# A change to a kernel

A Trainium2 kernel in Tile for eight cores. Each change is traced through the code before it is run; then its result is given, and at the end why.

## The inputs

From the reference program:

~~~python
kernel_name = 'mk_hybrid_d1_jaxref_r8_a6402f'
~~~

The reference program's inputs, by name, type and shape, before any split over the cores:

~~~text
L0_attn_a_x: bfloat16 [16, 512, 128]
L0_attn_a_w_in: bfloat16 [384, 128]
L0_attn_a_b_in: bfloat16 [384]
L0_attn_a_w_out: bfloat16 [128, 128]
L0_attn_a_b_out: bfloat16 [128]
L0_attn_b_Wqkv: bfloat16 [384, 128]
L0_attn_b_Wo: bfloat16 [128, 128]
L0_attn_b_log_xi: bfloat16 [16]
L0_attn_b_pi_gate_logit: bfloat16 [16]
L0_attn_b_e_gate_logit: bfloat16 [16]
L0_ffn_gate_w: bfloat16 [16, 128]
L0_ffn_Wg: bfloat16 [16, 256, 128]
L0_ffn_Wu: bfloat16 [16, 256, 128]
L0_ffn_Wd: bfloat16 [16, 128, 256]
L0_ffn_Ws_g: bfloat16 [256, 128]
L0_ffn_Ws_u: bfloat16 [256, 128]
L0_ffn_Ws_d: bfloat16 [128, 256]
~~~

## The kernel

This version passes the check below.

~~~python
import math
import numpy as np
import concourse.bass as bass
import concourse.tile as tile
from concourse import mybir
F32 = mybir.dt.float32
BF = mybir.dt.bfloat16
HF = mybir.dt.float16
I32 = mybir.dt.int32
AF = mybir.ActivationFunctionType
OP = mybir.AluOpType
AX = mybir.AxisListType
NB = 2
H = 16
RS8 = 1.0 / math.sqrt(8.0)
NEG = -30000.0
BOUND = 60.0
MAGIC = 12582912.0
def input_shard_spec():
    return {"L0_attn_a_x": (("core_a", "core_b", "hbm"), None, None)}
def _consts():
    p = np.arange(128)
    ident = np.eye(128, dtype=np.float32)
    tri = (p[:, None] <= p[None, :]).astype(np.float32)
    ones = np.ones((128, 128), np.float32)
    mk = np.where(p[:, None] > p[None, :], NEG, 0.0).astype(np.float32)
    q64 = np.arange(64)
    mka = np.where((p[:, None] % 64) > q64[None, :], NEG, 0.0)
    mqa = np.where(q64[None, :] > (p[:, None] % 64), NEG, 0.0)
    iota1 = np.broadcast_to((np.arange(64) + 1.0)[None, :], (128, 64))
    ind = np.zeros((128, 512), np.float32)
    ind[0, 0::4] = 1.0
    cb = np.concatenate([ident, tri, ones, mk, mk.T, mka, mqa, iota1, ind], axis=1)
    tok = (np.arange(4)[None, :] * 128 + p[:, None]).astype(np.float32)
    kfrac = np.arange(0, 8, 2, dtype=np.float32) / np.float32(8)
    invf = (np.float32(math.pi) ** (np.float32(1.0) - kfrac)).astype(np.float32)
    th1 = (tok[:, :, None] * invf[None, None, :]).astype(np.float32)
    posc = tok - 256.0
    cf = np.concatenate([ident, th1.reshape(128, 16), posc, np.full((128, 4), -0.5, np.float32), ones], axis=1)
    return cb.astype(np.float16), cf.astype(np.float32)
def kernel(tc, ins, outs):
    nc = tc.nc
    V, A, G, T, S = nc.vector, nc.scalar, nc.gpsimd, nc.tensor, nc.sync
    out = outs[0]
    cb_np, cf_np = _consts()
    cb_d = nc.inline_tensor(cb_np, name="cbf")
    cf_d = nc.inline_tensor(cf_np, name="cfp")
    from contextlib import ExitStack
    es = ExitStack()
    with es:
        cp = es.enter_context(tc.tile_pool(name="cp", bufs=1))
        wp = es.enter_context(tc.tile_pool(name="wp", bufs=2))
        pp = es.enter_context(tc.tile_pool(name="pp", bufs=2, space=bass.MemoryType.PSUM))
        def PW(name="W"):
            return pp.tile([128, 512], F32, name="pw", tag="W", bufs=2)
        def PWB():
            return pp.tile([128, 1024], HF, name="pwb", tag="W", bufs=2)
        def PSB():
            return pp.tile([128, 2048], HF, name="psb", tag="S", bufs=3)
        def both(g0, g1, lead):
            for _ in range(lead):
                next(g0)
                yield
            live = [g0, g1]
            while live:
                for g in list(live):
                    try:
                        next(g)
                        yield
                    except StopIteration:
                        live.remove(g)
        def PS2():
            return pp.tile([128, 2, 512], F32, name="ps2", tag="S", bufs=3)
        def after(inst, dep):
            cls = mybir.DependencyClass.NoSync if inst.ins.engine == dep.ins.engine else mybir.DependencyClass.Sync
            tc.add_manual_dep(inst.ins, dep.ins.name, mybir.DependencyInfo(cls, mybir.DependencyReason.DATA),
                              reason="order")
            return inst
        mark = {}
        PX = ins["L0_attn_a_x"]
        xs_all = cp.tile([128, NB, 128], BF, name="xs")
        S.dma_start(out=xs_all[:], in_=PX[:, :, :].rearrange("b (p r) d -> p b r d", r=4)[:, :, 0, :])
        xs = [xs_all[:, b:b + 1, :] for b in range(NB)]
        cf = cp.tile([128, cf_np.shape[1]], F32, name="cf")
        S.dma_start(out=cf[:], in_=cf_d[:, :])
        winT = cp.tile([128, 1, 384], BF, name="winT")
        S.dma_start_transpose(out=winT[:], in_=ins["L0_attn_a_w_in"][:, :])
        binb = cp.tile([128, 384], BF, name="binb")
        S.dma_start(out=binb[:], in_=ins["L0_attn_a_b_in"][:].unsqueeze(0).to_broadcast([128, 384]))
        cb = cp.tile([128, cb_np.shape[1]], HF, name="cb")
        S.dma_start(out=cb[:], in_=cb_d[:, :])
        gv = cp.tile([128, 3, 16], BF, name="gv")
        for i, nm in enumerate(["L0_attn_b_pi_gate_logit", "L0_attn_b_e_gate_logit", "L0_attn_b_log_xi"]):
            S.dma_start(out=gv[:, i, :], in_=ins[nm][:].unsqueeze(0).to_broadcast([128, 16]))
        woaT = cp.tile([128, 1, 128], BF, name="woaT")
        S.dma_start_transpose(out=woaT[:], in_=ins["L0_attn_a_w_out"][:, :])
        bout = cp.tile([1, 128], BF, name="bout")
        S.dma_start(out=bout[:], in_=ins["L0_attn_a_b_out"][:].unsqueeze(0))
        xb_all = cp.tile([128, NB, 4, 128], BF, name="xb")
        S.dma_start(out=xb_all[:], in_=PX[:, :, :].rearrange("b (j p) d -> p b j d", p=128))
        xb = [xb_all[:, b] for b in range(NB)]
        gwT = cp.tile([128, 1, 16], BF, name="gwT")
        S.dma_start_transpose(out=gwT[:], in_=ins["L0_ffn_gate_w"][:, :])
        wqkvT = cp.tile([128, 1, 384], BF, name="wqkvT")
        S.dma_start_transpose(out=wqkvT[:], in_=ins["L0_attn_b_Wqkv"][:, :])
        wobT = cp.tile([128, 1, 128], BF, name="wobT")
        S.dma_start_transpose(out=wobT[:], in_=ins["L0_attn_b_Wo"][:, :])
        wsg = cp.tile([128, 1, 256], BF, name="wsg")
        S.dma_start_transpose(out=wsg[:], in_=ins["L0_ffn_Ws_g"][:, :])
        wsu = cp.tile([128, 1, 256], BF, name="wsu")
        S.dma_start_transpose(out=wsu[:], in_=ins["L0_ffn_Ws_u"][:, :])
        wsd = cp.tile([128, 2, 128], BF, name="wsd")
        S.dma_start_transpose(out=wsd[:], in_=ins["L0_ffn_Ws_d"][:, :])
        wgT = cp.tile([128, 1, 4096], BF, name="wgT")
        S.dma_start_transpose(out=wgT[:], in_=ins["L0_ffn_Wg"][:, :, :].rearrange("e f d -> (e f) d"))
        wuT = cp.tile([128, 1, 4096], BF, name="wuT")
        S.dma_start_transpose(out=wuT[:], in_=ins["L0_ffn_Wu"][:, :, :].rearrange("e f d -> (e f) d"))
        wdT = cp.tile([128, 2, 2048], BF, name="wdT")
        S.dma_start_transpose(out=wdT[:], in_=ins["L0_ffn_Wd"][:, :, :].rearrange("e d f -> (e d) f"))
        o = 0
        def take(w):
            nonlocal o
            r = cb[:, o:o + w]
            o += w
            return r
        ident = take(128)
        tri = take(128)
        ones = take(128)
        mk_kq = take(128)
        mk_qk = take(128)
        mka = take(64)
        mqa = take(64)
        iota1 = take(64).rearrange("p (s t) -> p s t", t=2).unsqueeze(1).to_broadcast([128, 16, 32, 2])
        ind = take(512)
        identf = cf[:, 0:128]
        th1 = cf[:, 128:144].rearrange("p (j f) -> p j f", f=4)
        posc = cf[:, 144:148]
        mhalf = cf[:, 148:152]
        onesf = cf[:, 152:280]
        zeros = cp.tile([1, 288], HF, name="zeros")
        G.memset(zeros[:], 0.0)
        QK, VA = [], []
        for b in range(NB):
            t = cp.tile([128, 4, 2, 16, 32], HF, name=f"QK{b}")
            QK.append(t)
            v = cp.tile([128, 4, 16, 9], HF, name=f"VA{b}")
            VA.append(v)
        win32 = cp.tile([128, 384], F32, name="win32")
        G.tensor_copy(win32[:], winT[:, 0, :])
        def layernorm(x, nb, outb, out32=None, act=()):
            st = wp.tile([128, 4, 6], F32, name="st")
            mv = wp.tile([128, 4, 2], F32, name="mv")
            for j in range(nb):
                V.bn_stats(st[:, j, :], x[:, j, :])
            for j in range(nb):
                V.bn_aggr(mv[:, j, :], st[:, j, :])
            ve = wp.tile([128, 4], F32, name="ve")
            V.tensor_scalar(ve[:, 0:nb], mv[:, 0:nb, 1], 1e-5, None, op0=OP.add)
            rs = wp.tile([128, 4], F32, name="rs")
            G.tensor_tensor(rs[:, 0:nb], ve[:, 0:nb], mhalf[:, 0:nb], op=OP.pow)
            dst = out32 if out32 is not None else outb
            if act:
                nm = wp.tile([128, 4], F32, name="lnm")
                V.scalar_tensor_tensor(nm[:, 0:nb], mv[:, 0:nb, 0], -1.0, rs[:, 0:nb], op0=OP.mult, op1=OP.mult)
            for j in range(nb):
                if j in act:
                    A.activation(out=dst[:, j, :], in_=x[:, j, :], func=AF.Identity, scale=rs[:, j:j + 1],
                                 bias=nm[:, j:j + 1])
                else:
                    V.tensor_scalar(dst[:, j, :], x[:, j, :], mv[:, j, 0:1], rs[:, j:j + 1],
                                    op0=OP.subtract, op1=OP.mult)
            if out32 is not None and outb is not None:
                G.tensor_copy(outb[:, 0:nb, :], out32[:, 0:nb, :])
        def attn_a(b):
            xn = wp.tile([128, 1, 128], F32, name="xna")
            layernorm(xs[b], 1, None, xn)
            pt = PW()
            T.transpose(pt[:, 0:128], xn[:, 0, :], identf)
            yield
            xnT = wp.tile([128, 128], F32, name="xnaT")
            V.tensor_copy(xnT[:], pt[:, 0:128])
            pq = PW()
            T.matmul(pq[:, 0:384], xnT[:], win32[:], start=True, stop=True)
            yield
            qkv = wp.tile([128, 48, 8], F32, name="qkva")
            V.tensor_tensor(qkv[:].rearrange("p h d -> p (h d)"), pq[:, 0:384], binb[:], op=OP.add)
            qk = wp.tile([128, 32, 32], HF, name="qka")
            V.memset(qk[:].rearrange("p h r -> p (h r)"), 0.0)
            G.memset(qk[:, 16:32, 24:25], 1.0)
            V.tensor_copy(qk[:, :, 0:8], qkv[:, 0:32, :])
            V.tensor_tensor(qk[:, 0:16, 8:16], qkv[:, 0:16, :], qk[:, 0:16, 0:8], op=OP.subtract)
            V.tensor_tensor(qk[:, 16:32, 16:24], qkv[:, 16:32, :], qk[:, 16:32, 0:8], op=OP.subtract)
            G.tensor_copy(qk[:, 0:16, 16:24], qk[:, 0:16, 0:8])
            G.tensor_copy(qk[:, 16:32, 8:16], qk[:, 16:32, 0:8])
            va = wp.tile([128, 16, 17], HF, name="vaa")
            G.memset(va[:, :, 16:17], 1.0)
            V.tensor_copy(va[:, :, 0:8], qkv[:, 32:48, :])
            V.tensor_tensor(va[:, :, 8:16], qkv[:, 32:48, :], va[:, :, 0:8], op=OP.subtract)
            yield
            ptq = PWB()
            for g in range(8):
                T.transpose(ptq[:, 128 * g:128 * g + 128], qk[:, 4 * g:4 * g + 4, :], ident)
            qkT = wp.tile([128, 8, 128], HF, name="qkaT")
            mark["qkT"] = V.tensor_copy(qkT[:], ptq[:].rearrange("p (a b) -> p a b", b=128))
            def QT(h, sg_):
                return qkT[32 * (h % 4):32 * (h % 4) + 24, h // 4, 64 * sg_:64 * sg_ + 64]
            def KT(h, sg_):
                return qkT[32 * (h % 4):32 * (h % 4) + 24, 4 + h // 4, 64 * sg_:64 * sg_ + 64]
            mx = wp.tile([128, 4, 4], F32, name="mxa")
            for t2 in range(2):
                yield
                s1 = PS2()
                s1v = s1[:, :, 0:256].rearrange("p a (g k) -> p a g k", k=64)
                for g in range(4):
                    for a in range(2):
                        h = 4 * g + 2 * t2 + a
                        for sg_ in range(2):
                            T.matmul(s1v[64 * sg_:64 * sg_ + 64, a, g, :], QT(h, sg_), KT(h, sg_), start=(g == 0),
                                     stop=False, skip_group_check=True)
                for a in range(2):
                    T.matmul(s1v[:, a], ident, mqa.unsqueeze(1).to_broadcast([128, 4, 64]), start=False, stop=True,
                             skip_group_check=True)
                V.tensor_reduce(out=mx[:, 2 * t2:2 * t2 + 2, :], in_=s1v, axis=AX.X, op=OP.max)
            V.tensor_scalar(qk[:, 0:16, 24].rearrange("p (g a) -> p a g", a=4), mx[:], -1.0, None, op0=OP.mult)
            yield
            ptq2 = PWB()
            for g in range(4):
                T.transpose(ptq2[:, 128 * g:128 * g + 128], qk[:, 4 * g:4 * g + 4, :], ident)
            qT2 = wp.tile([128, 4, 128], HF, name="qaT2")
            V.tensor_copy(qT2[:], ptq2[:, 0:512].rearrange("p (a b) -> p a b", b=128))
            pT = wp.tile([128, 4, 4, 64], HF, name="pTa")
            for t2 in range(2):
                yield
                s2 = PS2()
                s2v = s2[:, :, 0:256].rearrange("p a (g k) -> p a g k", k=64)
                for g in range(4):
                    for a in range(2):
                        r0 = 32 * (2 * t2 + a)
                        for sg_ in range(2):
                            sl = slice(64 * sg_, 64 * sg_ + 64)
                            T.matmul(s2v[sl, a, g, :], qkT[r0:r0 + 25, 4 + g, sl], qT2[r0:r0 + 25, g, sl],
                                     start=(g == 0), stop=False, skip_group_check=True)
                for a in range(2):
                    T.matmul(s2v[:, a], ident, mka.unsqueeze(1).to_broadcast([128, 4, 64]), start=False, stop=True,
                             skip_group_check=True)
                mark["pTa"] = A.activation(out=pT[:, 2 * t2:2 * t2 + 2], in_=s2v, func=AF.Exp, scale=RS8)
            yield
            po = PW()
            pov = po[:, 0:272].rearrange("p (h d) -> p h d", d=17)
            for h in range(H):
                for sg_ in range(2):
                    sl = slice(64 * sg_, 64 * sg_ + 64)
                    T.matmul(pov[sl, h, :], pT[sl, h % 4, h // 4, :], va[sl, h, :], start=True, stop=True,
                             skip_group_check=True)
            rc = wp.tile([128, 16], F32, name="rca")
            mark["pv"] = V.reciprocal(rc[:], pov[:, :, 16])
            ol = wp.tile([128, 16, 8], F32, name="ola")
            V.tensor_copy(ol[:], pov[:, :, 8:16])
            on = wp.tile([128, 16, 8], F32, name="ona")
            V.tensor_tensor(on[:], pov[:, :, 0:8], ol[:], op=OP.add)
            V.tensor_tensor(on[:], on[:], rc[:].unsqueeze(2).to_broadcast([128, 16, 8]), op=OP.mult)
            yield
            pot = PW()
            T.transpose(pot[:, 0:128], on[:].rearrange("p h d -> p (h d)"), identf)
            oT = wp.tile([128, 2, 128, 4], HF, name="oTa")
            V.memset(oT[:].rearrange("p a s r -> p (a s r)"), 0.0)
            V.tensor_copy(oT[:, 0, :, 0], pot[:, 0:128])
            V.tensor_tensor(oT[:, 1, :, 0], pot[:, 0:128], oT[:, 0, :, 0], op=OP.subtract)
            oTf = oT[:].rearrange("p a s r -> p a (s r)")
            pr = PW()
            for j in range(4):
                js = slice(128 * j, 128 * j + 128)
                T.matmul(pr[:, js], oTf[:, 0, js], woaT[:, 0, :], start=True, stop=False)
                T.matmul(pr[:, js], oTf[:, 1, js], woaT[:, 0, :], start=False, stop=False)
                T.matmul(pr[:, js], ind[0:1, js], bout[:], start=False, stop=True)
            y = wp.tile([128, 4, 128], F32, name="x1", tag=f"x1_{b}", bufs=1)
            V.tensor_tensor(y[:], pr[:].rearrange("p (j d) -> p j d", d=128), xb[b], op=OP.add)
            x1[b] = y
        def head_tiles():
            hd = {"sc": wp.tile([128, 2, 4, 16], F32, name="sc", bufs=1),
                  "scb": wp.tile([128, 2, 4, 16], HF, name="scb", bufs=1)}
            for b in range(NB):
                hd["hb", b] = wp.tile([128, 4, 128], HF, name="hb")
                hd["hT", b] = wp.tile([128, 512], HF, name="hT")
            return hd
        def head(b, x, hd):
            h32 = wp.tile([128, 4, 128], F32, name="h32", bufs=2)
            layernorm(x, 4, hd["hb", b], h32, act=(2, 3))
            yield
            pt = PW()
            for j in range(4):
                T.transpose(pt[:, 128 * j:128 * j + 128], h32[:, j, :], identf)
            hT32 = wp.tile([128, 512], F32, name="hT32", bufs=1)
            A.copy(hT32[:], pt[:])
            V.tensor_copy(hd["hT", b][:], pt[:])
            yield
            pl = PW()
            lg = pl[:, 0:64].rearrange("p (j e) -> p j e", e=16)
            for j in range(4):
                T.matmul(lg[:, j, :], hT32[:, 128 * j:128 * j + 128], gw32[:], start=True, stop=True,
                         skip_group_check=True)
            yield
            mx = wp.tile([128, 4], F32, name="mxg")
            V.tensor_reduce(out=mx[:], in_=lg, axis=AX.X, op=OP.max)
            lm = wp.tile([128, 4, 16], F32, name="lm")
            V.tensor_tensor(lm[:], lg, mx[:].unsqueeze(2).to_broadcast([128, 4, 16]), op=OP.subtract)
            ex = wp.tile([128, 4, 16], F32, name="ex")
            hd["exi"] = A.activation(out=ex[:], in_=lm[:], func=AF.Exp)
            yield
            sm = wp.tile([128, 4], F32, name="smg")
            V.tensor_reduce(out=sm[:], in_=ex[:], axis=AX.X, op=OP.add)
            rc = wp.tile([128, 4], F32, name="rcg")
            V.reciprocal(rc[:], sm[:])
            sl = slice(2 * b, 2 * b + 2)
            V.tensor_tensor(hd["sc"][:, :, sl, :], ex[:].rearrange("p (q r) e -> p r q e", r=2),
                            rc[:].rearrange("p (q r) -> p r q", r=2).unsqueeze(3).to_broadcast([128, 2, 2, 16]),
                            op=OP.mult)
            mark["soft"] = G.tensor_copy(hd["scb"][:, :, sl, :], hd["sc"][:, :, sl, :])
        def ffn(xin, li, hd, ys=None):
            x16, hs, xg, wsl, selT, sel, eo = [{} for _ in range(7)]
            hT = [hd["hT", b] for b in range(NB)]
            hb = [hd["hb", b] for b in range(NB)]
            sc, scb, exi = hd["sc"], hd["scb"], hd["exi"]
            if li == 1:
                for b in range(NB):
                    x16[b] = wp.tile([128, 4, 128], HF, name="x16")
                    after(G.tensor_copy(x16[b][:], xin[b][:]), mark["soft"])
            ps = PW()
            for par in range(2):
                sct = T.transpose(ps[0:64, 128 * par:128 * par + 128], sc[:, par].rearrange("p a e -> p (a e)"), identf)
            scT = wp.tile([64, 256], F32, name="scT", bufs=1)
            V.tensor_copy(scT[:], ps[0:64, 0:256])
            top = wp.tile([64, 64], F32, name="top", bufs=1)
            wk = wp.tile([64, 256], F32, name="wk", bufs=1)
            def shared(b, f):
                gu = PS2()
                after(T.matmul(gu[:, 0, :], wsg[:, 0, 128 * f:128 * f + 128], hT[b][:], start=True, stop=True), sct)
                T.matmul(gu[:, 1, :], wsu[:, 0, 128 * f:128 * f + 128], hT[b][:], start=True, stop=True)
                gl = wp.tile([128, 512], HF, name="gls")
                after(A.activation(out=gl[:], in_=gu[:, 0, :], func=AF.Gelu), exi)
                if f == 0:
                    hs[b] = wp.tile([128, 2, 512], HF, name="hs")
                V.tensor_tensor(hs[b][:, f, :], gl[:], gu[:, 1, :], op=OP.mult)
            cur = scT
            for r in range(8):
                V.max(top[:, 8 * r:8 * r + 8], cur[:])
                if r < 7:
                    V.match_replace(wk[:], top[:, 8 * r:8 * r + 8], cur[:], -1e30)
                    cur = wk
                if r % 2 == 0:
                    shared(r // 4, (r // 2) % 2)
                yield
            tsw = wp.tile([64, 64], F32, name="tsw", bufs=1)
            V.stream_shuffle(tsw[:], top[:], [(i + 16) % 32 for i in range(32)])
            tm = wp.tile([64, 64], F32, name="tm", bufs=1)
            V.tensor_tensor(tm[:], top[:], tsw[:, ::-1], op=OP.max)
            thr = wp.tile([64, 1], F32, name="thr")
            V.tensor_reduce(out=thr[:], in_=tm[:], axis=AX.X, op=OP.min)
            msk = wp.tile([64, 256], HF, name="msk", bufs=1)
            V.tensor_scalar(msk[:], scT[:], thr[:], None, op0=OP.is_ge)
            yield
            pm = PWB()
            for par in range(2):
                T.transpose(pm[:, 64 * par:64 * par + 64], msk[:, 128 * par:128 * par + 128], ident[0:64, 0:64])
            mt = wp.tile([128, 4, 2, 16], HF, name="mt")
            V.tensor_copy(mt[:].rearrange("p q r e -> p r q e"),
                          pm[:, 0:128].rearrange("p (r q e) -> p r q e", r=2, e=16))
            mtv = mt[:].rearrange("p (b a) r e -> p b (a r) e", b=2)
            pc = PW()
            pos = pc[:, 0:128].rearrange("p (b j e) -> p b j e", b=2, e=16)
            for i in range(3):
                T.matmul(pos[:, :, i + 1:4, :], ones, mtv[:, :, i:i + 1, :].to_broadcast([128, 2, 3 - i, 16]),
                         start=(i == 0), stop=False, skip_group_check=True)
            T.matmul(pc[:, 0:128], tri, mt[:].rearrange("p q r e -> p (q r e)"), start=False, stop=True,
                     skip_group_check=True)
            pmk = wp.tile([128, 8, 16, 2], HF, name="pmk", bufs=1)
            V.tensor_tensor(pmk[:], pc[:, 0:128].rearrange("p (j e) -> p j e", e=16).unsqueeze(3)
                            .to_broadcast([128, 8, 16, 2]),
                            mt[:].rearrange("p q r e -> p (q r) e").unsqueeze(3).to_broadcast([128, 8, 16, 2]),
                            op=OP.mult)
            yield
            for b in range(NB):
                sel[b] = wp.tile([128, 4, 16, 64], HF, name="sel")
                selT[b] = wp.tile([128, 8, 512], HF, name="selT")
                for j in range(4):
                    V.tensor_tensor(sel[b][:, j].rearrange("p e (s t) -> p e s t", t=2), iota1,
                                      pmk[:, 4 * b + j].unsqueeze(2).to_broadcast([128, 16, 32, 2]), op=OP.is_equal)
                    S.dma_start_transpose(out=selT[b][:, :, 128 * j:128 * j + 128],
                                          in_=sel[b][:, j].rearrange("p e s -> p (e s)"))
                    yield
            for b in range(NB):
                sf = sel[b][:].rearrange("p j e s -> p j (e s)")
                xg[b] = wp.tile([128, 16, 64], HF, name="xg")
                pg2 = PS2()
                for n in range(2):
                    pg = pg2[:, n, :]
                    for j in range(4):
                        T.matmul(pg, hb[b][:, j, :], sf[:, j, 512 * n:512 * n + 512], start=(j == 0), stop=(j == 3))
                    A.copy(xg[b][:, 8 * n:8 * n + 8, :].rearrange("p e s -> p (e s)"), pg)
                    yield
                pwt = PW()
                wv = pwt[:, 0:16].rearrange("p (q e) -> p q e", e=2)
                for q in range(8):
                    for j in range(4):
                        T.matmul(wv[:, q, :], sf[:, j, 128 * q:128 * q + 128],
                                 scb[:, j % 2, 2 * b + j // 2, 2 * q:2 * q + 2], start=(j == 0), stop=(j == 3),
                                 skip_group_check=True)
                wsl[b] = wp.tile([128, 8], F32, name="wsl")
                V.tensor_copy(wsl[b][0:64, :], wv[0:64, :, 0])
                V.tensor_copy(wsl[b][64:128, :], wv[64:128, :, 1])
                yield
            mark["selT"] = selT
            bk = [ffn_back(b, xin[b], li, None if ys is None else ys[b], x16, hs[b], xg[b], wsl[b], selT[b])
                  for b in range(NB)]
            yield from both(bk[0], bk[1], 5 if li == 1 else 1)
        def ffn_back(b, x, li, y, x16, hs, xg, wsl, selT):
            if li == 1:
                x16 = x16[b]
            eo = wp.tile([128, 8, 128], HF, name="eo")
            for e4 in range(4):
                yield
                gu = PS2()
                g4 = gu[:, 0, :].rearrange("p (e f s) -> p e f s", f=2, s=64)
                u4 = gu[:, 1, :].rearrange("p (e f s) -> p e f s", f=2, s=64)
                for ee in range(4):
                    e = 4 * e4 + ee
                    for f in range(2):
                        c0 = e * 256 + f * 128
                        T.matmul(g4[:, ee, f, :], wgT[:, 0, c0:c0 + 128], xg[:, e, :], start=True, stop=True,
                                 skip_group_check=True)
                        T.matmul(u4[:, ee, f, :], wuT[:, 0, c0:c0 + 128], xg[:, e, :], start=True, stop=True,
                                 skip_group_check=True)
                gl = wp.tile([128, 512], HF, name="gle")
                A.activation(out=gl[:], in_=gu[:, 0, :], func=AF.Gelu)
                he = wp.tile([128, 4, 2, 64], HF, name="he")
                V.tensor_tensor(he[:].rearrange("p e f s -> p (e f s)"), gl[:], gu[:, 1, :], op=OP.mult)
                pe_ = PW()
                for ee in range(4):
                    e = 4 * e4 + ee
                    sl = slice(64 * (ee % 2), 64 * (ee % 2) + 64)
                    for f in range(2):
                        T.matmul(pe_[sl, 128 * (ee // 2):128 * (ee // 2) + 128], he[:, ee, f, :],
                                 wdT[:, f, 128 * e:128 * e + 128], start=(f == 0), stop=(f == 1),
                                 skip_group_check=True)
                V.tensor_tensor(eo[:, 2 * e4:2 * e4 + 2, :], pe_[:, 0:256].rearrange("p (q d) -> p q d", d=128),
                                wsl[:, 2 * e4:2 * e4 + 2].unsqueeze(2).to_broadcast([128, 2, 128]), op=OP.mult)
            yield
            po = PW()
            for j in range(4):
                js = slice(128 * j, 128 * j + 128)
                tk = js if li == 0 else slice(j, 512, 4)
                if li == 1:
                    for jj in range(4):
                        T.matmul(po[32 * jj:32 * jj + 32, js], ident[:, j:128:4], x16[:, jj, :], start=True, stop=False,
                                 skip_group_check=True)
                for f in range(2):
                    T.matmul(po[:, js], hs[:, f, tk], wsd[:, f, :], start=(f == 0 and li == 0), stop=False,
                             skip_group_check=True)
                for q in range(8):
                    T.matmul(po[:, js], selT[:, q, tk], eo[:, q, :], start=False, stop=(q == 7),
                             skip_group_check=True)
            if li == 0:
                y = wp.tile([128, 4, 128], F32, name="xf", tag=f"xf{li}_{b}", bufs=1)
                V.tensor_tensor(y[:], po[:].rearrange("p (j d) -> p j d", d=128), x[:], op=OP.add)
                x2[b] = y
            else:
                yf = y[:].rearrange("p j d -> p (j d)")
                V.tensor_copy(yf[:, 0:256], po[:, 0:256])
                A.copy(yf[:, 256:512], po[:, 256:512])
        def make_qT(b, qT, c):
            for g2 in range(2):
                ptb = PWB()
                for gg in range(2):
                    for j in range(4):
                        T.transpose(ptb[:, 512 * gg + 128 * j:512 * gg + 128 * j + 128],
                                    QK[b][:, j, c, 8 * g2 + 4 * gg:8 * g2 + 4 * gg + 4, :], ident)
                t = wp.tile([128, 2, 512], HF, name="qkT", tag=f"qkT{c}{g2}")
                V.tensor_copy(t[:].rearrange("p c t -> p (c t)"), ptb[:])
                for gg in range(2):
                    qT[c, 2 * g2 + gg] = t[:, gg, :]
        def attn_b(b, x):
            xn = wp.tile([128, 4, 128], HF, name="xnb", tag="hb")
            layernorm(x, 4, xn)
            pt = PWB()
            for j in range(4):
                T.transpose(pt[:, 128 * j:128 * j + 128], xn[:, j, :], ident)
            yield
            xnT = wp.tile([128, 512], HF, name="xnbT")
            V.tensor_copy(xnT[:], pt[:, 0:512])
            qk, va = QK[b], VA[b]
            n2 = wp.tile([128, 4, 2, 16], F32, name="n2")
            tcv = tcos[:].rearrange("p (j g) -> p j g", j=4)
            tsv = tsin[:].rearrange("p (j g) t -> p j g t", j=4)
            for j in range(4):
                yield
                pq = PW()
                T.matmul(pq[:, 0:384], xnT[:, 128 * j:128 * j + 128], wqkvT[:, 0, :], start=True, stop=True)
                sq = wp.tile([128, 32, 8], F32, name="sq")
                A.activation(out=sq[:].rearrange("p h d -> p (h d)"), in_=pq[:, 0:256], func=AF.Square)
                V.tensor_reduce(out=n2[:, j].rearrange("p c h -> p (c h)"), in_=sq[:], axis=AX.X, op=OP.add)
                t1 = wp.tile([128, 2, 64, 2], F32, name="t1")
                t2 = wp.tile([128, 2, 64, 2], F32, name="t2")
                for c in range(2):
                    pv = pq[:, 128 * c:128 * c + 128].rearrange("p (g t) -> p g t", t=2)
                    V.tensor_tensor(t1[:, c], pv, tcv[:, j, :].unsqueeze(2).to_broadcast([128, 64, 2]), op=OP.mult)
                    V.tensor_tensor(t2[:, c], pv[:, :, ::-1], tsv[:, j], op=OP.mult)
                G.tensor_tensor(qk[:, j, :, :, 0:8],
                                t1[:].rearrange("p c (h f) t -> p c h (f t)", h=16),
                                t2[:].rearrange("p c (h f) t -> p c h (f t)", h=16), op=OP.add)
                A.copy(va[:, j, :, 0:8], pq[:, 256:384].rearrange("p (h d) -> p h d", d=8))
            yield
            qT = {}
            make_qT(b, qT, 1)
            yield
            n1 = wp.tile([128, 16], F32, name="n1")
            V.tensor_reduce(out=n1[:], in_=n2[:, :, 1, :].rearrange("p j h -> p h j"), axis=AX.X, op=OP.max)
            pn = PW()
            T.transpose(pn[0:16, 0:128], n1[:], identf)
            km = wp.tile([16, 1], F32, name="km")
            V.tensor_reduce(out=km[:], in_=pn[0:16, 0:128], axis=AX.X, op=OP.max)
            dg = wp.tile([16, 16], F32, name="dg")
            V.tensor_scalar(dg[:], identf[0:16, 0:16], km[:], None, op0=OP.mult)
            pf = PW()
            T.matmul(pf[:, 0:16], onesf[0:16, :], dg[:], start=True, stop=True)
            qk2 = wp.tile([128, 4, 16], F32, name="qk2")
            V.tensor_tensor(qk2[:], n2[:, :, 0, :], pf[:, 0:16].unsqueeze(1).to_broadcast([128, 4, 16]), op=OP.mult)
            bd = BOUND * math.sqrt(8.0)
            V.tensor_scalar(qk2[:], qk2[:], -0.5 / bd, 0.5 * bd, op0=OP.mult, op1=OP.add)
            V.scalar_tensor_tensor(qk2[:], qk2[:], 0.0, esh[:].unsqueeze(1).to_broadcast([128, 4, 16]),
                                   op0=OP.min, op1=OP.add)
            V.tensor_scalar(qk[:, :, 0, :, 12], qk2[:], -60000.0, None, op0=OP.max)
            yield
            make_qT(b, qT, 0)
            yield "qT"
            on = wp.tile([128, 4, 16, 8], HF, name="onb")
            rmin = wp.tile([128, 2], F32, name="rmin")
            for hf in range(2):
                po = pp.tile([128, 4, 8, 9], F32, name="po", tag="W", bufs=2)
                T.matmul(po[:], zeros[0:1, 0:128], zeros[0:1, 0:288], start=True, stop=False, skip_group_check=True)
                for hp in range(4):
                    for kbs in ((0,), (1,), (2, 3)):
                        yield
                        ps = PS2()
                        offs = {}
                        n = 0
                        for kb in kbs:
                            offs[kb] = n
                            n += 512 - 128 * kb
                        for kb in kbs:
                            c0 = offs[kb]
                            w = 512 - 128 * kb
                            for i in range(2):
                                h = 8 * hf + 2 * hp + i
                                r0 = 32 * (h % 4)
                                T.matmul(ps[:, i, c0:c0 + w], qT[1, h // 4][r0:r0 + 32, 128 * kb:128 * kb + 128],
                                         qT[0, h // 4][r0:r0 + 32, 128 * kb:512], start=True, stop=True,
                                         skip_group_check=True)
                        pT = wp.tile([128, 2, 512], BF, name="pTb", bufs=4)
                        A.activation(out=pT[:, :, 0:n], in_=ps[:, :, 0:n], func=AF.Exp, scale=RS8)
                        if len(kbs) == 1:
                            dg_ = pT[:, :, 0:128]
                            V.tensor_tensor(dg_, dg_, trib[:].unsqueeze(1).to_broadcast([128, 2, 128]), op=OP.mult)
                        else:
                            dg_ = pT[:].rearrange("p i (a c) -> p i a c", a=2)[:, :, :, 0:128]
                            V.tensor_tensor(dg_, dg_, trib[:].unsqueeze(1).unsqueeze(1)
                                            .to_broadcast([128, 2, 2, 128]), op=OP.mult)
                        for i in range(2):
                            h = 8 * hf + 2 * hp + i
                            for kb in kbs:
                                for qb in range(kb, 4):
                                    c0 = offs[kb] + 128 * (qb - kb)
                                    T.matmul(po[:, qb, h % 8, :], pT[:, i, c0:c0 + 128], va[:, kb, h, :],
                                             start=False, stop=(kb == qb), skip_group_check=True)
                V.tensor_reduce(out=rmin[:, hf:hf + 1], in_=po[:, :, :, 8], axis=AX.XY, op=OP.min)
                rc = wp.tile([128, 4, 8], F32, name="rcb")
                V.reciprocal(rc[:], po[:, :, :, 8])
                for j in range(4):
                    V.tensor_tensor(on[:, j, 8 * hf:8 * hf + 8, :], po[:, j, :, 0:8],
                                    rc[:, j, :].unsqueeze(2).to_broadcast([128, 8, 8]), op=OP.mult)
            yield
            V.tensor_scalar(bad[:, 2 * b:2 * b + 2], rmin[:], 1e-27, None, op0=OP.is_lt)
            x3[b] = wp.tile([128, 4, 128], F32, name="x3", tag=f"x1_{b}", bufs=1)
            out_b(b, x, on, x3[b])
        def out_b(b, x, on, y):
            ptb = PWB()
            for j in range(4):
                T.transpose(ptb[:, 128 * j:128 * j + 128], on[:, j].rearrange("p h d -> p (h d)"), ident)
            oT = wp.tile([128, 512], HF, name="oTb")
            V.tensor_copy(oT[:], ptb[:, 0:512])
            pr = PW()
            for j in range(4):
                js = slice(128 * j, 128 * j + 128)
                T.matmul(pr[:, js], oT[:, js], wobT[:, 0, :], start=True, stop=True)
            V.tensor_tensor(y[:], pr[:].rearrange("p (j d) -> p j d", d=128), x[:], op=OP.add)
        def attn_b_slow(b, x, y):
            qT = {}
            make_qT(b, qT, 1)
            make_qT(b, qT, 0)
            va = VA[b]
            on = wp.tile([128, 4, 16, 8], HF, name="onb")
            for h in range(H):
                r0 = 32 * (h % 4)
                st = [PS2(), PS2()]
                sv = [st[0][:, 0, 0:128], st[0][:, 1, 0:256], st[1][:, 0, 0:384], st[1][:, 1, 0:512]]
                mx = wp.tile([128, 4], F32, name="mxs")
                for qb in range(4):
                    nk = 128 * (qb + 1)
                    T.matmul(sv[qb][:, nk - 128:nk], ident, mk_qk, start=True, stop=False, skip_group_check=True)
                    T.matmul(sv[qb], qT[0, h // 4][r0:r0 + 12, 128 * qb:128 * qb + 128],
                             qT[1, h // 4][r0:r0 + 12, 0:nk], start=False, stop=True, skip_group_check=True)
                    V.tensor_reduce(out=mx[:, qb:qb + 1], in_=sv[qb], axis=AX.X, op=OP.max)
                nm = wp.tile([128, 4], F32, name="nms")
                V.tensor_scalar(nm[:], mx[:], -RS8, None, op0=OP.mult)
                po = PW()
                pov = po[:, 0:36].rearrange("p (q d) -> p q d", d=9)
                for qb in range(4):
                    nk = 128 * (qb + 1)
                    pe_ = wp.tile([128, 512], HF, name="pes", tag="gls")
                    A.activation(out=pe_[:, 0:nk], in_=sv[qb], func=AF.Exp, scale=RS8, bias=nm[:, qb:qb + 1])
                    ptb = PWB()
                    for kb in range(qb + 1):
                        T.transpose(ptb[:, 128 * kb:128 * kb + 128], pe_[:, 128 * kb:128 * kb + 128], ident)
                    pts = wp.tile([128, 512], HF, name="pts", tag="gle")
                    A.copy(pts[:, 0:nk], ptb[:, 0:nk])
                    for kb in range(qb + 1):
                        T.matmul(pov[:, qb, :], pts[:, 128 * kb:128 * kb + 128], va[:, kb, h, :],
                                 start=(kb == 0), stop=(kb == qb), skip_group_check=True)
                rc = wp.tile([128, 4], F32, name="rcs")
                V.reciprocal(rc[:], pov[:, :, 8])
                V.tensor_tensor(on[:, :, h, :], pov[:, :, 0:8], rc[:].unsqueeze(2).to_broadcast([128, 4, 8]),
                                op=OP.mult)
            out_b(b, x, on, y)
        def part(g, mark=None):
            for m in g:
                if mark is not None and m == mark:
                    return
                yield
        def drive(*ps):
            live = [[g, 0, n] for g, n in ps]
            while live:
                q = min(live, key=lambda t: t[1] / t[2])
                try:
                    next(q[0])
                    q[1] += 1
                except StopIteration:
                    live.remove(q)
        x1, x2, x3, x4 = [None] * 2, [None] * 2, [None] * 2, [None] * 2
        drive((attn_a(0), 10), (attn_a(1), 10))
        ge = cp.tile([128, 3, 16], F32, name="ge")
        after(A.activation(out=ge[:], in_=gv[:], func=AF.Exp, scale=-1.0), mark["qkT"])
        sg = cp.tile([128, 2, 16], F32, name="sg")
        V.tensor_scalar(sg[:], ge[:, 0:2, :], 1.0, None, op0=OP.add)
        sgr = cp.tile([128, 2, 16], F32, name="sgr")
        V.reciprocal(sgr[:], sg[:])
        cdec = cp.tile([128, 16], F32, name="cdec")
        V.tensor_tensor(cdec[:], sgr[:, 1, :], ge[:, 2, :], op=OP.mult)
        V.tensor_scalar(cdec[:], cdec[:], math.sqrt(8.0), None, op0=OP.mult)
        chi = cp.tile([128, 16], HF, name="chi")
        V.tensor_copy(chi[:], cdec[:])
        clo = cp.tile([128, 16], HF, name="clo")
        V.tensor_tensor(clo[:], cdec[:], chi[:], op=OP.subtract)
        esh = cp.tile([128, 16], F32, name="esh")
        V.tensor_scalar(esh[:], cdec[:], -127.0, 25.0 * math.sqrt(8.0), op0=OP.mult, op1=OP.add)
        V.tensor_scalar(esh[:], esh[:], 0.0, None, op0=OP.min)
        gw32 = cp.tile([128, 16], F32, name="gw32")
        after(G.tensor_copy(gw32[:], gwT[:, 0, :]), mark["qkT"])
        th = cp.tile([128, 4, 16, 4], F32, name="th")
        for j in range(4):
            V.tensor_tensor(th[:, j], th1[:, j, :].unsqueeze(1).to_broadcast([128, 16, 4]),
                            sgr[:, 0, :].unsqueeze(2).to_broadcast([128, 16, 4]), op=OP.mult)
        thf = th[:].rearrange("p j h f -> p (j h f)")
        nn = cp.tile([128, 256], F32, name="nn")
        V.tensor_scalar(nn[:], thf, 1.0 / (2 * math.pi), MAGIC, op0=OP.mult, op1=OP.add)
        V.tensor_scalar(nn[:], nn[:], MAGIC, None, op0=OP.subtract)
        rr = cp.tile([128, 256], F32, name="rr")
        V.scalar_tensor_tensor(rr[:], nn[:], -6.28125, thf, op0=OP.mult, op1=OP.add)
        V.scalar_tensor_tensor(rr[:], nn[:], -(2 * math.pi - 6.28125), rr[:], op0=OP.mult, op1=OP.add)
        V.tensor_scalar(rr[:], rr[:], 3.1415925, -3.1415925, op0=OP.min, op1=OP.max)
        ra = cp.tile([128, 256], F32, name="ra")
        V.scalar_tensor_tensor(ra[:], rr[:], -1.0, rr[:], op0=OP.mult, op1=OP.min)
        V.tensor_scalar(ra[:], ra[:], math.pi / 2, None, op0=OP.add)
        tcos = cp.tile([128, 256], F32, name="tcos")
        after(A.activation(out=tcos[:], in_=ra[:], func=AF.Sin), mark["pTa"])
        tsin = cp.tile([128, 256, 2], F32, name="tsin")
        after(A.activation(out=tsin[:, :, 1], in_=rr[:], func=AF.Sin), mark["pTa"])
        V.tensor_scalar(tsin[:, :, 0], tsin[:, :, 1], -1.0, None, op0=OP.mult)
        def aug(b):
            t = QK[b]
            after(G.memset(t[:].rearrange("p j c h r -> p (j c h r)"), 0.0), mark["soft"])
            G.memset(VA[b][:], 1.0)
            for r, src in ((8, chi), (9, clo)):
                G.tensor_copy(t[:, :, 0, :, r], src[:].unsqueeze(1).to_broadcast([128, 4, 16]))
                G.tensor_scalar(t[:, :, 1, :, r + 2], src[:].unsqueeze(1).to_broadcast([128, 4, 16]), -1.0, None,
                                op0=OP.mult)
                G.tensor_copy(t[:, :, 0, :, r + 2], posc.unsqueeze(2).to_broadcast([128, 4, 16]))
                G.tensor_copy(t[:, :, 1, :, r], posc.unsqueeze(2).to_broadcast([128, 4, 16]))
            G.memset(t[:, :, 1, :, 12], 1.0)
        bad = cp.tile([128, 4], F32, name="bad")
        trib = cp.tile([128, 128], BF, name="trib")
        after(G.tensor_copy(trib[:], tri), mark["pv"])
        for b in range(NB):
            x4[b] = cp.tile([128, 4, 128], BF, name=f"x4_{b}")
        hd0 = head_tiles()
        drive((head(0, x1[0], hd0), 1), (head(1, x1[1], hd0), 1.2))
        for b in range(NB):
            aug(b)
        drive((ffn(x1, 0, hd0), 1))
        b0, b1 = attn_b(0, x2[0]), attn_b(1, x2[1])
        drive((part(b0, "qT"), 8))
        drive((b0, 25), (part(b1, "qT"), 16))
        hd1 = head_tiles()
        drive((b1, 25), (head(0, x3[0], hd1), 12))
        pb = PW()
        T.matmul(pb[0:1, 0:4], onesf[:, 0:1], bad[:], start=True, stop=True)
        fl = wp.tile([1, 1], F32, name="fl")
        V.tensor_reduce(out=fl[:], in_=pb[0:1, 0:4], axis=AX.X, op=OP.add)
        fi = wp.tile([1, 1], I32, name="fi")
        V.tensor_copy(fi[:], fl[:])
        nbad = nc.values_load(fi[0:1, 0:1], engines=(mybir.EngineType.Activation, mybir.EngineType.PE,
                                                     mybir.EngineType.DVE, mybir.EngineType.Pool),
                              min_val=0, max_val=512)
        drive((head(1, x3[1], hd1), 1))
        with tc.If(nbad > 0):
            for b in range(NB):
                attn_b_slow(b, x2[b], x3[b])
                drive((head(b, x3[b], hd1), 1))
        ov = out[:, :, :].rearrange("(r b) (p j) d -> b p r (j d)", b=2, j=4)
        def exchange(b):
            ev = QK[b][:].rearrange("p j c h r -> p (j c h r)").rearrange("p (r f) -> p r f", r=8).bitcast(BF)
            mine = x4[b][:].rearrange("p j d -> p (j d)")
            if b == 0:
                for i in range(NB):
                    G.tensor_copy(QK[i][:, 0, 0, 0, 0:1], mark["selT"][0][:, 0, 384:385])
                    G.tensor_copy(QK[i][:, 0, 0, 0, 0:1], mark["selT"][1][:, 0, 384:385])
            with tc.collective(replica_groups=[list(range(8))], shared_outs=[ev], sems=1) as cc:
                (recv,) = cc.sems
                inc = cc.remote_dma_broadcast_einops(ev, mine, remote_sem=recv, repeat="R p f -> S p R f")
                cc.wait_inc(recv, inc, acquire=[ev])
            for r in range(0, 8, 4):
                S.dma_start(out=ov[b, :, r:r + 4], in_=ev[:, r:r + 4, :])
        drive((ffn(x3, 1, hd1, x4), 1))
        exchange(0)
        exchange(1)
~~~

## The check

Each version is built for the chip and then run in the instruction-level simulator with its race detector on. The run must end, and the outputs must be finite and agree with the reference within bounds. A version can fail by a data race, a semaphore race, a deadlock, NaN or inf, wrong values, a read of memory that it has not written, or a refusal by the build. The simulator fills memory that was never written with NaN and refuses most reads of bytes that still belong to an earlier tile. Tile gives a tile its slot at its first write; tiles of one tag take their slots in the order in which the code first writes them, while other ready work may be reordered; a deadlock over slots is found when the kernel is built.

## Change 1, to the kernel above

~~~diff
--- before.py
+++ after.py
@@ -51,10 +51,14 @@
         cp = es.enter_context(tc.tile_pool(name="cp", bufs=1))
         wp = es.enter_context(tc.tile_pool(name="wp", bufs=2))
         pp = es.enter_context(tc.tile_pool(name="pp", bufs=2, space=bass.MemoryType.PSUM))
+        turn = {"n": 0, "alone": False}
+        def wtag():
+            turn["n"] ^= 1
+            return "W1" if turn["alone"] or turn["n"] else "W0"
         def PW(name="W"):
-            return pp.tile([128, 512], F32, name="pw", tag="W", bufs=2)
+            return pp.tile([128, 512], F32, name="pw", tag=wtag(), bufs=1)
         def PWB():
-            return pp.tile([128, 1024], HF, name="pwb", tag="W", bufs=2)
+            return pp.tile([128, 1024], HF, name="pwb", tag=wtag(), bufs=1)
         def PSB():
             return pp.tile([128, 2048], HF, name="psb", tag="S", bufs=3)
         def both(g0, g1, lead):
@@ -535,7 +539,7 @@
             on = wp.tile([128, 4, 16, 8], HF, name="onb")
             rmin = wp.tile([128, 2], F32, name="rmin")
             for hf in range(2):
-                po = pp.tile([128, 4, 8, 9], F32, name="po", tag="W", bufs=2)
+                po = pp.tile([128, 4, 8, 9], F32, name="po", tag="W0", bufs=1)
                 T.matmul(po[:], zeros[0:1, 0:128], zeros[0:1, 0:288], start=True, stop=False, skip_group_check=True)
                 for hp in range(4):
                     for kbs in ((0,), (1,), (2, 3)):
@@ -611,7 +615,7 @@
                     V.tensor_reduce(out=mx[:, qb:qb + 1], in_=sv[qb], axis=AX.X, op=OP.max)
                 nm = wp.tile([128, 4], F32, name="nms")
                 V.tensor_scalar(nm[:], mx[:], -RS8, None, op0=OP.mult)
-                po = PW()
+                po = pp.tile([128, 512], F32, name="po", tag="W0", bufs=1)
                 pov = po[:, 0:36].rearrange("p (q d) -> p q d", d=9)
                 for qb in range(4):
                     nk = 128 * (qb + 1)
@@ -707,9 +711,11 @@
         drive((ffn(x1, 0, hd0), 1))
         b0, b1 = attn_b(0, x2[0]), attn_b(1, x2[1])
         drive((part(b0, "qT"), 8))
+        turn["alone"] = True
         drive((b0, 25), (part(b1, "qT"), 16))
         hd1 = head_tiles()
         drive((b1, 25), (head(0, x3[0], hd1), 12))
+        turn["alone"] = False
         pb = PW()
         T.matmul(pb[0:1, 0:4], onesf[:, 0:1], bad[:], start=True, stop=True)
         fl = wp.tile([1, 1], F32, name="fl")
@@ -721,9 +727,11 @@
                               min_val=0, max_val=512)
         drive((head(1, x3[1], hd1), 1))
         with tc.If(nbad > 0):
+            turn["alone"] = True
             for b in range(NB):
                 attn_b_slow(b, x2[b], x3[b])
                 drive((head(b, x3[b], hd1), 1))
+        turn["alone"] = False
         ov = out[:, :, :].rearrange("(r b) (p j) d -> b p r (j d)", b=2, j=4)
         def exchange(b):
             ev = QK[b][:].rearrange("p j c h r -> p (j c h r)").rearrange("p (r f) -> p r f", r=8).bitcast(BF)
~~~

### Trace

1. Hunks in order.
 (a) Adds `turn` and `wtag()`; `PW` and `PWB` move from tag "W" with bufs=2 to "W0" or "W1" with bufs=1.
 (b) `attn_b`'s `po` becomes tag "W0", bufs=1.
 (c) `attn_b_slow`'s `po` was `PW()`; now it is [128, 512] F32 on "W0".
 (d) `turn["alone"]` goes True after `drive((part(b0, "qT"), 8))` and False before `pb`.
 (e) It goes True again inside the `tc.If` and False after it.
 No semaphore, SBUF tag or index changes.

2. PSUM space. Before: "W" 2 × 2 KiB and "S" 3 × 4 KiB, 16 KiB in all, that is 8 banks. After: W0 one bank, W1 one bank, S six banks, again 8. `PWB` is 1024 × 2 B = 2 KiB. `po` is 288 × 4 = 1152 B, padded to one bank. `PSB` is never called. The sum is exact and fits.

3. `wtag()` by hand. n starts at 0; the first call makes it 1 and returns "W1", the second makes it 0 and returns "W0", the third "W1". With alone set, n still flips but the answer is always "W1". `turn` is a dict, so the inner function needs no nonlocal. The generators call `PW` lazily, so the value of alone at drive time counts.

4. Difference from the old pool: two shared slots let tile k take whichever slot is free, while alternation makes k wait for k-2 exactly. Question: can the release of k-2 depend on k? First trips in `attn_a`: pt0 W1, pt1 W0, pq0 W1, pq1 W0. pq0 needs pt0's reader `V.tensor_copy(xnT[:], pt[:, 0:128])`, which is written just before pq0. The same lockstep holds for ptq, ptq2 and po. Last step: pot0 W1, pr0 W0 (po1's readers stand in the step before), pot1 W1 (after pot0's readers), pr1 W0. No cycle.

5. `head` has a bufs=1 tile, `hT32`, which could link the two heads. `drive` with weights 1 and 1.2 runs h0 step 1, h1 step 1, h1 step 2, h0 step 2, h1 step 3, h0 step 3. The W order is therefore pt(h1), pt(h0), pl(h1), pl(h0). pt(h0) cannot be released until `A.copy(hT32[:], pt[:])` gets hT32, which pl(h1)'s matmuls must first release. If pl(h1) needed pt(h0)'s slot, the two would wait on each other for ever. Alternation gives pl(h1) the tag of pt(h1), two calls earlier, whatever the parity at entry. pt(h1) has both copies behind it, so pl(h1) runs, hT32 frees, pt(h0) drains and pl(h0) follows. The suspicion closes on the parity of those four calls.

6. `ffn`: ps, pm, pc and the two pwt are each read in the step that writes them. In `ffn_back` each `pe_` is read by the `eo` multiply in its own step, and po by y or the yf copies. With lead 5 for li == 1, po of batch 0 may be written before its eo is ready, holding a slot. Its eo comes from `pe_` tiles earlier in the code; those on its own tag precede it in order, and those on the other tag do not wait for it. Later tiles wait for po, and po depends on none of them.

7. `part(b0, "qT")` while alone is False: pt, four pq, two ptb, pn, pf, two ptb, from one generator. pf's `dg` needs km, which reads pn; pn is not needed after km. Each earlier tile has its readers ahead of the next same-tag request.

8. Alone phase, first drive. b0 opens po on W0 with the zero matmul and holds it through 12 score groups, which use S and `pTb` only. b1's part takes W1 for every tile. One slot suffices if no generator holds two W tiles at once and each is drained without a later one: pt is read by xnT before pq; pq by sq, t1, t2 and va before the next pq; ptb by its copy; pn by km before pf; pf by qk2 before the next ptb. All hold.

9. Could b0's `out_b` land between b1's pt and its reader, which stands after a yield? ptb(b0) would then wait for pt(b1); the reader `V.tensor_copy(xnT[:], pt[:, 0:512])` needs only pt and a slot of "xnbT", which has two slots. It does not need ptb, and ready work may be reordered past the blocked transposes. The release comes. po of hf=1 waits on W0 for hf=0's rmin, reciprocal and four multiplies, none of which touches W1.

10. Second alone drive: b1 holds po on W0 while head(0, x3[0]) uses W1 for pt, then pl. With one head only, hT32 has no rival. pl's readers after its yield (mx, lm) need only pl and their own wp tiles. b1's ptb and pr queue on W1 behind or ahead of these without a cycle. b0 is exhausted by then, so x3[0] exists.

11. The flag returns to False before `pb` and again after the `tc.If`, so pb, head(1) and the second ffn alternate again; no po on W0 is open, since b1 is exhausted. In the `tc.If`, each `po` on W0 lives across the `ptb` tiles on W1, each of which is read by `A.copy(pts...)` before the next. `out_b` and the head there use W1 one at a time.

12. Bank contents. The Trainium skill's PSUM page says `first_mm` clears bits over the bank and the written quadrants, so stale bits in a reused bank matter only where a group lacks it. `attn_b`'s po starts with `T.matmul(po[:], zeros...` and start=True; pos starts with i == 0; slow `pov` has start=(kb == 0) per column group. Which physical bank is given changes nothing. Reuse waits on the earlier tile's release, so PE writes do not meet ScalarE or VectorE reads of the old tile.

13. Operands keep their shapes and engines, and every read column is written under its own tile. The riskiest new access is pl of the heads behind the shared hT32, closed by strict alternation; next is the single W1 slot in the alone phases, closed by each W1 tile being drained without a later one. No cycle, new stale read or new bank conflict appears, so the forecast is that the version passes.

Verdict before the run: it passes the check (chance of passing: 91 in 100).

### Result

The version passed the check.

## Why change 1 passed

A near version deadlocked:

~~~text
concourse.bass_interp.DeadlockException: Deadlock detected!
Tile pwb_2396 (needed by I-2397, InstMatmult from kernel.py::626) is waiting for a slot of tag 'W1' of pool 'pp' (bufs=1); all of that tag's slots are held by pw_2386.
Tile ps2_2492 (needed by I-2500, InstMatmult from kernel.py::612) is waiting for a slot of tag 'S' of pool 'pp' (bufs=3); all of that tag's slots are held by ps2_2430, ps2_2431, ps2_2491.
Tile pes_2448 (needed by I-2449, InstActivation from kernel.py::623) is waiting for a slot of tag 'gls' of pool 'wp' (bufs=2); all of that tag's slots are held by pes_2394, pes_2414.
[cut]
~~~

From that version to this one:

~~~diff
--- before.py
+++ after.py
@@ -616,5 +616,5 @@
                 nm = wp.tile([128, 4], F32, name="nms")
                 V.tensor_scalar(nm[:], mx[:], -RS8, None, op0=OP.mult)
-                po = PW()
+                po = pp.tile([128, 512], F32, name="po", tag="W0", bufs=1)
                 pov = po[:, 0:36].rearrange("p (q d) -> p q d", d=9)
                 for qb in range(4):
@@ -728,7 +728,9 @@
         drive((head(1, x3[1], hd1), 1))
         with tc.If(nbad > 0):
+            turn["alone"] = True
             for b in range(NB):
                 attn_b_slow(b, x2[b], x3[b])
                 drive((head(b, x3[b], hd1), 1))
+        turn["alone"] = False
         ov = out[:, :, :].rearrange("(r b) (p j) d -> b p r (j d)", b=2, j=4)
         def exchange(b):
~~~

Tile gives tiles of one tag their slots in the order of first write, and a slot returns only after the old tile's last reader. That rule, together with the code, decides the case.

The place that could most easily break is `attn_b_slow`. Its `po` stays live over all four `qb` trips, until `V.reciprocal(rc[:], pov[:, :, 8])` and the multiply have read it. Each trip opens a `ptb` in between.

In the near version `po = PW()` alternates with those `ptb` calls. If `po` takes W1, `ptb` for qb=0 takes W0 and `ptb` for qb=1 takes W1. That `ptb` waits for `po`, while `po` still needs the matmuls fed from that `ptb`. Starting on W0 gives the same clash.

The message fits: `pwb_2396` waits for 'W1', held by `pw_2386`, which is `po`: numbering tiles and instructions in code order from `po` at 2386 gives `pes_2394`, `pwb_2396` and its first transpose I-2397 for qb=1. The full `gls` and `S` tags are likely its consequences: later `pes` tiles and the scores of later heads queue behind.

Here `tag="W0"` for `po` and `turn["alone"] = True` inside the `If` keep the two apart: every `ptb` goes to W1 and is emptied by `A.copy(pts[:, 0:nk], ptb[:, 0:nk])`. Either line without the other would still let a `ptb` meet `po` on one tag (not run).

The trace in hindsight. Step 11 decided the case: it places the slow path's `po` on W0 across the `ptb` tiles on W1 and names the copy that empties each one. The near version failed at that spot, although step 13 ranked `pl` behind `hT32` as the riskiest access.

Recounted: PSUM is 2 + 2 + 12 = 16 KiB; `po` is 288 × 4 = 1152 B; the heads' order is pt(h1), pt(h0), pl(h1), pl(h0); each `hf` has 4 × 3 = 12 score groups.

The pass settles, for the build, the slot doubts of steps 4 to 11. It settles nothing about the chip.

To carry over. When a shared PSUM tag with two slots is split into alternating tags with one slot each, list every tile that lives across later allocations, in rarely taken branches too, and check that none of those allocations falls on its tag before its last reader.
